# A change to a kernel

A Trainium2 kernel in raw Bass. Each change is traced through the code before it is run; then its result is given, and at the end why.

## The inputs

From the reference program:

~~~python
kernel_name = 'mk_sandwich_d1_jaxref_r8_6a41fa'
~~~

The reference program's inputs, by name, type and shape:

~~~text
L0_attn_x: float32 [16, 256, 128]
L0_attn_w_q: float32 [128, 128]
L0_attn_b_q: float32 [128]
L0_attn_w_k: float32 [128, 128]
L0_attn_b_k: float32 [128]
L0_attn_w_v: float32 [128, 128]
L0_attn_b_v: float32 [128]
L0_attn_w_o: float32 [128, 128]
L0_attn_b_o: float32 [128]
L0_ffn_gate_w: float32 [32, 128]
L0_ffn_e_bias: float32 [32]
L0_ffn_up_w: float32 [32, 64, 128]
L0_ffn_down_w: float32 [32, 128, 64]
L0_ffn_shared_up_w: float32 [256, 128]
L0_ffn_shared_down_w: float32 [128, 256]
~~~

## The kernel

This version passes the check below. Parts that the changes do not touch are left out, as marked.

~~~python
from contextlib import ExitStack
import numpy as np
import concourse.bass as bass
from concourse import mybir
F32 = mybir.dt.float32
BF16 = mybir.dt.bfloat16
F32R = mybir.dt.float32r
I32 = mybir.dt.int32
ALU = mybir.AluOpType
ACT = mybir.ActivationFunctionType
AX = mybir.AxisListType
P = 128
NB, T, D = 16, 256, 128
H, DK = 16, 8
TH = T // P
NT = NB * TH
NBLK = H // 2
UB = NBLK // 2
NU = 2 * NB
SLOTS = 6
Q_PARTS = (0, 0, 0, 1, 1, 2)
K_PARTS = (0, 1, 2, 0, 1, 0)
QK_ROWS = SLOTS * DK
M_ROWS = 3
DIFF_ROWS = 2 * QK_ROWS + 2 * M_ROWS
RING = 4
S2_RING = 3
SCALE = float(DK) ** -0.5
VC = 32
E, EI, GROUPS, TOPG, TOPK = 32, 64, 8, 4, 6
ROUTED_SCALE = 2.5
SI = 256
TILE = 512
NTILE = NB * T // TILE
C4 = TILE // P
RBLK = E * EI // P
FBLK = RBLK + SI // P
HRING = 4
AHEAD = 3
FIRST = 2 * AHEAD
ROUTE_AT = ((3, 4, 5, 6, 7, 8, 9, 10, 11, 12, 13, 14),
            (0, 1, 2, 3, 4, 5, 6, 8, 9, 11, 12, 13))
ROUTE_FIRST = (((), (), (), (0,), (), (), (), (1,)),
               ((2, 3), (4,), (), (5, 6, 7), (8, 9), (10, 11), (), ()))
NORM_X1_AT = ((12, 13, 14, 15), (10, 11, 12, 13))
NORM_Y_AT = ((3, 4, 5, 6), (1, 3, 4, 5))
PREP = (6, 9)
LAG = 3
HIGH_MASK = -(1 << 12)
CUT = TILE // P
NCUT = -(-FBLK // CUT)
CUT_BATCH = 4
EPS = 1e-5
RSQRT_MAGIC = 0x5F3759DF
LN_LINKS = 17
RT_LINKS = 38
class Link:
    def __init__(self, eng, sem, base):
        self.eng, self.sem, self.base, self.n = eng, sem, base, 0
    def __call__(self, instruction):
        self.n += 1
        instruction.then_inc(self.sem, 1)
        self.eng.wait_ge(self.sem, self.base + self.n)
def block_kernel(nc, x, wq, wk, wv, wo, bq, bk, bv, bo, gate, ebias, up, shup, down, shdown,
                 ident_f, ident_b, sel, out):
    with ExitStack() as ctx:
        def sb(name, shape, dt=F32):
            return ctx.enter_context(nc.sbuf_tensor(name, shape, dt))
        def ps(name, shape):
            return ctx.enter_context(nc.psum_tensor(name, shape, F32))
        def sem(name):
            return ctx.enter_context(nc.semaphore(name))
        q_scratch = nc.dram_tensor("q_scratch", (NB, SLOTS, 4, DK, UB, T), BF16).ap()
        k_scratch = nc.dram_tensor("k_scratch", (NB, SLOTS, 4, DK, UB, T), BF16).ap()
        xbig = sb("xbig", [P, NT, D])
        ybig = sb("ybig", [P, NT, D])
        wq_sb, wk_sb = sb("wq_sb", [P, D]), sb("wk_sb", [P, D])
        wv_sb, wo_sb = sb("wv_sb", [P, D]), sb("wo_sb", [P, D])
# ... lines 79 to 85 left out
        sel_sb = sb("sel_sb", [3 * E, RBLK, P], BF16)
        stats, stats2, stats3, stats4 = (sb(n, [P, c, 6]) for n, c in (
            ("stats", NT), ("stats2", C4), ("stats3", C4), ("stats4", C4)))
        rs1, nm1 = sb("rs1", [P, NT]), sb("nm1", [P, NT])
        rs2, nm2 = sb("rs2", [P, C4]), sb("nm2", [P, C4])
        rs3, nm3 = sb("rs3", [P, C4]), sb("nm3", [P, C4])
        rs4, nm4 = sb("rs4", [P, C4]), sb("nm4", [P, C4])
        nw_v, nw_t, nw_m, nw_d, nw_h = (sb(f"nw_{n}", [P, NT]) for n in "vtmdh")
        work2, work3, work4 = ([sb(f"work{k}_{n}", [P, C4]) for n in "vtmdh"] for k in (2, 3, 4))
        tiny = sb("tiny", [P, 2])
# ... lines 96 to 152 left out
        wb_loaded = sem("wb_loaded")
# ... lines 154 to 157 left out
        ln1_stats = sem("ln1_stats")
        ln1_rest_done = sem("ln1_rest_done")
        ln1_rest_link = sem("ln1_rest_link")
# ... lines 161 to 178 left out
        mT_kept = sem("mT_kept")
# ... lines 180 to 186 left out
        o_kept = sem("o_kept")
# ... lines 188 to 202 left out
        xT_kept = sem("xT_kept")
# ... lines 204 to 207 left out
        e_done = sem("e_done")
# ... lines 209 to 226 left out
        N_WQK, N_WA, N_WB = 5, 5, 10
        N_PARTS = 16 * 6
        Y_ALL = NB
        block = ctx.enter_context(nc.Block())
        def x1_bank(i):
            return pX[:, :] if i < 2 else pF[(i - 1) % 2]
        def part3(eng, wait, b):
            wait(part2_done, b + 1)
            eng.tensor_tensor(q_parts[b % 2][:, 2], q_rest[:, :], q_parts[b % 2][:, 1], ALU.subtract)
            eng.tensor_tensor(k_parts[b % 2][:, 2], k_rest[:, :], k_parts[b % 2][:, 1],
                              ALU.subtract).then_inc(part3_done, 1)
        def norm_chain(eng, wait, link, st, work, rs, nm, before_write=None):
            v, t, m, d, half = work
            even, odd = st[:, :, 0:3], st[:, :, 3:6]
            eng.tensor_tensor(d, even[:, :, 1], odd[:, :, 1], ALU.subtract)
            eng.tensor_tensor(m, even[:, :, 1], odd[:, :, 1], ALU.add)
            link(eng.tensor_tensor(v, even[:, :, 2], odd[:, :, 2], ALU.add))
            eng.tensor_tensor(d, d, d, ALU.mult)
            eng.tensor_scalar(m, m, -0.5, None, ALU.mult)
            link(eng.tensor_scalar(v, v, 1.0 / D, EPS, ALU.mult, ALU.add))
            link(eng.tensor_scalar(d, d, 0.25, None, ALU.mult))
            link(eng.tensor_tensor(v, v, d, ALU.add))
            if before_write:
                wait(*before_write)
            eng.tensor_scalar(half, v, -0.5, None, ALU.mult)
            link(eng.tensor_scalar(rs.bitcast(I32), v.bitcast(I32), -0.5, float(RSQRT_MAGIC), ALU.mult, ALU.add))
            for _ in range(3):
                link(eng.tensor_tensor(t, rs, rs, ALU.mult))
                link(eng.tensor_tensor(t, t, half, ALU.mult))
                link(eng.tensor_scalar(t, t, 1.5, None, ALU.add))
                link(eng.tensor_tensor(rs, rs, t, ALU.mult))
            return eng.tensor_tensor(nm, m, rs, ALU.mult)
        @block.sync
        def _(sp):
            xd = x.rearrange("(n p) d -> p n d", p=P)
            sp.dma_start(xbig[:, 0:FIRST], xd[:, 0:FIRST]).then_inc(xq_loaded[0], 16)
            sp.dma_start(idf[:, :], ident_f).then_inc(wqk_loaded, 16)
            sp.dma_start(wq_sb[:, :], wq).then_inc(wqk_loaded, 16)
# ... lines 265 to 271 left out
            sp.dma_start(bo_sb[:, :], bo.unsqueeze(0).to_broadcast((P, D))).then_inc(wa_loaded, 16)
            sp.dma_start(xbig[:, FIRST:NT], xd[:, FIRST:NT]).then_inc(xq_loaded[1], 16)
            def write_parts(b):
                sp.wait_ge(part3_done, b + 1)
# ... lines 276 to 287 left out
            def load_unit(u):
                b, half = divmod(u, 2)
                sp.wait_ge(scratch_done[b % 2], N_PARTS * (b // 2 + 1))
                if u >= RING:
                    sp.wait_ge(s2_done, TH * UB * (u - RING + 1))
                for hh in range(2):
                    rows = slice(QK_ROWS * hh, QK_ROWS * (hh + 1))
                    for dst, scratch in ((qp[u % RING][rows, hh], q_scratch), (kp[u % RING][rows], k_scratch)):
                        sp.dma_start(dst, scratch[b, :, 2 * half + hh].rearrange("s d j t -> s d (j t)")
                                     ).then_inc(packed[u % RING], 16)
            def load_max(u):
                sp.wait_ge(mT_kept, u + 1)
                for hh in range(2):
                    at, n = 2 * QK_ROWS + M_ROWS * hh, M_ROWS * UB
                    sp.dma_start(qp[u % RING][at:at + M_ROWS, hh], mT_sb[u % 2][n * hh:n * (hh + 1), :]
                                 ).then_inc(m_packed[u % RING], 16)
# ... lines 304 to 316 left out
            for b in range(NB):
# ... lines 318 to 325 left out
                if b == 1:
                    for dst, src in wb:
                        sp.dma_start(dst, src).then_inc(wb_loaded, 16)
            od = out.rearrange("(n p) d -> p n d", p=P)
            for i in range(NTILE - 1):
# ... lines 331 to 338 left out
            sp.wait_ge(stored[1], 16 * (NTILE // 2 + 1))
        @block.gpsimd
        def _(pool):
            nc.gpsimd.memset(tiny[:, 0:1], 0.0).then_inc(tiny_set, 1)
            for i in range(RING):
                ins = nc.gpsimd.memset(qp[i][:, :, :, :].rearrange("p a b c -> p (a b c)").bitcast(F32), 0.0)
            ins.then_inc(preset, 1)
            nc.gpsimd.memset(m_zero[:, :, :, :], 0.0)
            for i in range(3):
                nc.gpsimd.memset(tied[i][:, :, :], 0.0)
            for i in range(2):
                nc.gpsimd.memset(vv[i][:, :, :, DK + 1:VC], 0.0)
                ins = nc.gpsimd.memset(vv[i][:, :, :, DK:DK + 1], 1.0)
            ins.then_inc(preset, 1)
            def split_max(u):
                pool.wait_ge(max_done, 2 * UB * (u + 1))
                if u >= 1:
                    pool.wait_ge(mT_done, u)
                link = Link(pool, mparts_link, 3 * u)
                m, zero = mneg[u % 2], m_zero[:, :, :, :]
                link(nc.gpsimd.tensor_tensor(m_parts[:, :, :, 0], m[:, :, :, :], zero, ALU.add))
                link(nc.gpsimd.tensor_tensor(m_rest[:, :, :, :], m[:, :, :, :], m_parts[:, :, :, 0], ALU.subtract))
                link(nc.gpsimd.tensor_tensor(m_parts[:, :, :, 1], m_rest[:, :, :, :], zero, ALU.add))
                nc.gpsimd.tensor_tensor(m_parts[:, :, :, 2], m_rest[:, :, :, :], m_parts[:, :, :, 1],
                                        ALU.subtract).then_inc(mparts_done, 1)
            def norm(i, link_sem, stats_sem, st, work, rs, nm, used, ready):
                link = Link(pool, link_sem, LN_LINKS * i)
                pool.wait_ge(stats_sem, i + 1)
                norm_chain(nc.gpsimd, pool.wait_ge, link, st[:, :, :],
                           [w[:, :] for w in work], rs[:, :], nm[:, :],
                           (used, i) if i >= 1 else None).then_inc(ready, 1)
                assert link.n == LN_LINKS
            def chain_y(i):
                norm(i, ln2_link, y_stats, stats2, work2, rs2, nm2, yn_done, ln2_done)
            def chain_x1(i):
                norm(i, ln3_link, x1_stats, stats3, work3, rs3, nm3, xn2_done, ln3_done)
            def chain_f(i):
                norm(i, ln4_link, f_stats, stats4, work4, rs4, nm4, fn_done, ln4_done)
            def residual1(i):
                pool.wait_ge(yn_done, i + 1)
                xi = xbig[:, C4 * i:C4 * (i + 1)]
                nc.gpsimd.tensor_tensor(xi, xi, yn[:, :, :], ALU.add).then_inc(x1_done, 1)
            def residual2(i):
                pool.wait_ge(fn_done, i + 1)
                if i >= 2:
                    pool.wait_ge(stored[i % 2], 16 * (i // 2))
                nc.gpsimd.tensor_tensor(ot[i % 2][:, :, :], xbig[:, C4 * i:C4 * (i + 1)], fn[:, :, :],
                                        ALU.add).then_inc(ot_done, 1)
            for u in range(NU):
                split_max(u)
                if u % 2 and u // 2 - 1 + AHEAD < NB:
                    part3(nc.gpsimd, pool.wait_ge, u // 2 - 1 + AHEAD)
                if u == 0:
                    pool.wait_ge(ln1_stats, 1)
                    norm_chain(nc.gpsimd, pool.wait_ge, Link(pool, ln1_rest_link, 0), stats[:, FIRST:NT],
                               [w[:, FIRST:NT] for w in (nw_v, nw_t, nw_m, nw_d, nw_h)],
                               rs1[:, FIRST:NT], nm1[:, FIRST:NT]).then_inc(ln1_rest_done, 1)
                for i in range(2):
                    if u == 2 * PREP[i] + 2:
                        chain_y(i)
                    if u == 2 * PREP[i] + 3:
                        residual1(i)
                    if u == 2 * PREP[i] + 4:
                        chain_x1(i)
            chain_y(2)
            for i in range(NTILE):
                if i + 2 < NTILE:
                    residual1(i + 2)
                    chain_x1(i + 2)
                if i >= 1:
                    chain_f(i - 1)
                if i + 3 < NTILE:
                    chain_y(i + 3)
                if i >= 1:
                    residual2(i - 1)
        @block.scalar
        def _(act):
            def normalise(out_, in_, rs, nm):
                return nc.scalar.activation(out_, in_, ACT.Identity, bias=nm, scale=rs)
            def copy(out_, in_):
                return nc.scalar.activation(out_, in_, ACT.Copy)
            def norm_x(b):
                act.wait_ge(*((ln1_done, 1) if TH * b < FIRST else (ln1_rest_done, 1)))
                if b >= 1:
                    act.wait_ge(xnT_done, b)
                for th in range(TH):
                    t = TH * b + th
                    ins = normalise(xn[:, th], xbig[:, t], rs1[:, t:t + 1], nm1[:, t:t + 1])
                ins.then_inc(xn_done, 1)
            def keep_xnT(b):
                act.wait_ge(xnT_done, b + 1)
                if b >= 2:
                    act.wait_ge(v_done, b - 1)
                copy(xnT[b % 2][:, :], pX[:, 0:T]).then_inc(xnT_kept, 1)
            def part1(b):
                act.wait_ge(qk_done, b + 1)
                if b >= 2:
                    act.wait_ge(scratch_done[b % 2], N_PARTS * (b // 2))
                nc.scalar.activation(q_parts[b % 2][:, 0], pX[:, 0:T], ACT.Identity, bias=bqk_sb[:, 0:1])
                nc.scalar.activation(k_parts[b % 2][:, 0], pX[:, T:2 * T], ACT.Identity,
                                     bias=bqk_sb[:, 1:2]).then_inc(part1_done, 1)
            def part2(b):
                act.wait_ge(rest_done, b + 1)
                copy(q_parts[b % 2][:, 1], q_rest[:, :])
                copy(k_parts[b % 2][:, 1], k_rest[:, :]).then_inc(part2_done, 1)
            def keep_mT(u):
                act.wait_ge(mT_done, u + 1)
                if u >= 2:
                    act.wait_ge(m_packed[(u - 2) % RING], 2 * 16 * ((u - 2) // RING + 1))
                copy(mT_sb[u % 2][:, :], pXb[0:2 * M_ROWS * UB, 0:T]).then_inc(mT_kept, 1)
            def exp(b, j):
                if b >= 1:
                    act.wait_ge(pv_done, 4 * (b - 1) + j // 2 + 1)
                for sh in range(TH):
                    n = TH * (NBLK * b + j) + sh
                    act.wait_ge(s2_done, n + 1)
                    nc.scalar.activation(probs[j][:, sh], pS2[n % S2_RING][:, :, :], ACT.Exp,
                                         scale=SCALE).then_inc(exp_done, 1)
            def keep_oT(b, half):
                act.wait_ge(pv_done, 4 * b + 2 * half + 2)
                if b >= 1:
                    act.wait_ge(o_done, TH * b)
                copy(oT_sb[:, 2 * half:2 * half + 2, :], pO[:, :, :]).then_inc(oT_kept, 1)
            def keep_onT(b):
                act.wait_ge(onT_done, b + 1)
                if b >= 1:
                    act.wait_ge(y_done, b)
                copy(onT[:, :], pY[:, 0:T]).then_inc(onT_kept, 1)
            def norm_y(i, c):
                if c == 0:
                    act.wait_ge(ln2_done, i + 1)
                    if i >= 1:
                        act.wait_ge(x1_done, i)
                ins = normalise(yn[:, c], ybig[:, C4 * i + c], rs2[:, c:c + 1], nm2[:, c:c + 1])
                if c == C4 - 1:
                    ins.then_inc(yn_done, 1)
            def norm_x1(i, c):
                if c == 0:
                    act.wait_ge(ln3_done, i + 1)
                    if i >= 1:
                        act.wait_ge(x2T_done, i)
                ins = normalise(xn2[:, c], xbig[:, C4 * i + c], rs3[:, c:c + 1], nm3[:, c:c + 1])
                if c == C4 - 1:
                    ins.then_inc(xn2_done, 1)
            def keep_xT(i):
                act.wait_ge(x2T_done, i + 1)
                if i >= 1:
                    act.wait_ge(logit_done, i)
                    act.wait_ge(xlo_done, i)
                copy(xT[:, :], x1_bank(i)).then_inc(xT_kept, 1)
            def high_x(i):
                act.wait_ge(xcut_done, i + 1)
                if i >= 2:
                    act.wait_ge(up_done, FBLK * (i - 1))
                copy(x_hi[i % 2], x_cut).then_inc(xhi_done, 1)
            def high_up(c):
                act.wait_ge(wcut_done, c + 1)
                blocks = slice(CUT * c, min(CUT * (c + 1), FBLK))
                copy(up_hi[:, blocks].rearrange("p a b -> p (a b)"),
                     w_cut[:, 0:P * (blocks.stop - blocks.start)]).then_inc(whi_done, 1)
            def exp_logits(i):
                act.wait_ge(logit_done, i + 1)
                if i >= 1:
                    act.wait_ge(cparts_done, i)
                nc.scalar.activation(e_sb[:, :, :], pX[:, 0:C4 * E], ACT.Exp, scale=-1.0).then_inc(e_done, 1)
            def keep_cT(i):
                act.wait_ge(cT_done, i + 1)
                if i >= 2:
                    act.wait_ge(spread_done, RBLK * (i - 1))
                copy(cT[i % 2][:, :], pXb[0:3 * E, 0:TILE]).then_inc(cT_kept, 1)
            def relu_square(i, k):
# ... lines 510 to 513 left out
                if k < RBLK:
                    if RBLK * i + k >= 2:
                        act.wait_ge(h_done, RBLK * i + k - 1)
                    dst = r2_sb[k % 2][:, :]
                else:
                    act.wait_ge(down_done, n - HRING + 1)
                    dst = h_sb[n % HRING]
                nc.scalar.activation(dst, r_sb[k % 2][:, :], ACT.Square).then_inc(sq_done, 1)
            def keep_fT(i):
                act.wait_ge(down_done, FBLK * (i + 1))
                if i >= 1:
                    act.wait_ge(f_done, i)
                copy(fT_sb[:, :], pF[i % 2]).then_inc(fT_kept, 1)
            def norm_f(i, c):
                if c == 0:
                    act.wait_ge(ln4_done, i + 1)
                    if i >= 1:
                        act.wait_ge(ot_done, i)
                ins = normalise(fn[:, c], pN[:, D * c:D * (c + 1)], rs4[:, c:c + 1], nm4[:, c:c + 1])
                if i == NTILE - 1:
                    ins.then_inc(fn_last, 1)
                elif c == C4 - 1:
                    ins.then_inc(fn_done, 1)
            act.wait_ge(tiny_set, 1)
            nc.scalar.activation(tiny[:, 1:2], tiny[:, 0:1], ACT.Exp)
            act.wait_ge(wqk_loaded, 16 * N_WQK)
            act.wait_ge(xq_loaded[0], 16)
            for b in range(AHEAD):
                norm_x(b)
                keep_xnT(b)
                part1(b)
                if b + 1 < AHEAD:
                    part2(b)
            keep_mT(0)
            act.wait_ge(xq_loaded[1], 16)
            for b in range(NB):
                proj = b + AHEAD < NB
                for j in range(NBLK):
                    exp(b, j)
                    if j == 0:
                        if b - 1 + AHEAD < NB:
                            part2(b - 1 + AHEAD)
                        keep_mT(2 * b + 1)
                    if j == 1 and b >= 1:
                        keep_oT(b - 1, 1)
                    if j == 2 and proj:
                        norm_x(b + AHEAD)
                    if j == 3 and CUT_BATCH <= b < CUT_BATCH + NCUT:
                        high_up(b - CUT_BATCH)
                    if j == 7 and b == NB - 1:
                        high_x(0)
                    if j == 4:
                        if proj:
                            keep_xnT(b + AHEAD)
                        if b == NB - 3:
                            keep_xT(0)
                        if b >= 1:
                            keep_onT(b - 1)
                    if j == 5:
                        if b + 1 < NB:
                            keep_mT(2 * b + 2)
                        keep_oT(b, 0)
                    if j == 6 and proj:
                        part1(b + AHEAD)
                    if j == 7:
                        if b == NB - 3:
                            exp_logits(0)
                    if b in PREP and j in (6, 7):
                        for c in (2 * (j - 6), 2 * (j - 6) + 1):
                            norm_y(PREP.index(b), c)
                    if b == PREP[0] + 2 and j in (2, 3):
                        for c in (2 * (j - 2), 2 * (j - 2) + 1):
                            norm_x1(0, c)
                    if b == NB - 1 and j in (2, 3):
                        for c in (2 * (j - 2), 2 * (j - 2) + 1):
                            norm_x1(1, c)
            for i in range(NTILE):
                for k in range(FBLK):
                    relu_square(i, k)
                    if i == 0 and k == 1:
                        keep_cT(0)
                    if i == 0:
                        if k == 0:
                            keep_oT(NB - 1, 1)
                        if k == 7:
                            keep_onT(NB - 1)
                    if i == 0 and k == 1:
                        keep_xT(1)
                    if i + 1 < NTILE:
                        if k == (2 if i == 0 else 0):
                            exp_logits(i + 1)
                        if k == 15:
                            high_x(i + 1)
                        if k == 16:
                            keep_cT(i + 1)
                    if i + 2 < NTILE:
# ... lines 610 to 613 left out
                        if k == 17 - (i >= 1):
                            keep_xT(i + 2)
                    if i >= 1:
                        if k == 2:
# ... lines 618 to 624 left out
        def _(dve):
            def rest(b):
                dve.wait_ge(part1_done, b + 1)
                if b >= 1:
                    dve.wait_ge(part3_done, b)
                for i, (left, parts) in enumerate(((q_rest, q_parts[b % 2]), (k_rest, k_parts[b % 2]))):
                    ins = nc.vector.scalar_tensor_tensor(out=left[:, :], in0=pX[:, T * i:T * (i + 1)],
                                                         scalar=bqk_sb[:, i:i + 1], in1=parts[:, 0],
                                                         op0=ALU.add, op1=ALU.subtract)
                ins.then_inc(rest_done, 1)
            def keep_v(b):
                dve.wait_ge(v_done, b + 1)
                if b >= 2:
                    dve.wait_ge(pv_done, 4 * (b - 1))
                nc.vector.tensor_tensor(vv[b % 2][:, :, :, 0:DK],
                                        pY[:, 0:T].rearrange("p (a h d) -> p a h d", a=TH, h=H),
                                        bv_sb[:, :].rearrange("p (h d) -> p h d", h=H).unsqueeze(1)
                                        .to_broadcast((P, TH, H, DK)),
                                        ALU.add).then_inc(v_kept, 1)
            def row_max(u, k):
                if k == 0 and u >= 2:
                    dve.wait_ge(mparts_done, u - 1)
                for hh in range(2):
                    dve.wait_ge(s1_done, 2 * (UB * u + k) + hh + 1)
                    nc.vector.tensor_reduce(mneg[u % 2][:, :, hh, k], pS1[hh][:, :].rearrange("p (a s) -> p a s", a=TH),
                                            AX.X, ALU.max, negate=True).then_inc(max_done, 1)
            def norm_o(b, th):
                dve.wait_ge(o_done, TH * b + th + 1)
                o = (pX, pY)[th][:, :].rearrange("p (h c) -> p h c", c=VC)
                nc.vector.reciprocal(o_rec[:, th], o[:, :, DK]).then_inc(rec_done, 1)
                dve.wait_ge(rec_done, TH * b + th + 1)
                if b >= 1:
                    dve.wait_ge(onT_done, b)
                nc.vector.tensor_tensor(o_sb[:, th].rearrange("p (h d) -> p h d", h=H), o[:, :, 0:DK],
                                        o_rec[:, th].unsqueeze(2).to_broadcast((P, H, DK)),
                                        ALU.mult).then_inc(o_kept, 1)
            def keep_y(b):
                dve.wait_ge(y_done, b + 1)
                nc.vector.tensor_tensor(ybig[:, TH * b:TH * (b + 1)],
                                        pY[:, 0:T].rearrange("p (a e) -> p a e", a=TH),
                                        bo_sb[:, :].unsqueeze(1).to_broadcast((P, TH, D)),
                                        ALU.add).then_inc(y_kept, 1)
            def stats_y(i):
                dve.wait_ge(y_kept, 2 * (i + 1))
                if i >= 1:
                    dve.wait_ge(ln2_done, i)
                for c in range(C4):
                    ins = nc.vector.bn_stats(stats2[:, c, :], ybig[:, C4 * i + c])
                ins.then_inc(y_stats, 1)
            def stats_x1(i):
                dve.wait_ge(x1_done, i + 1)
                if i >= 1:
                    dve.wait_ge(ln3_done, i)
                for c in range(C4):
                    ins = nc.vector.bn_stats(stats3[:, c, :], xbig[:, C4 * i + c])
                ins.then_inc(x1_stats, 1)
            def stats_f(i):
                dve.wait_ge(f_done, i + 1)
                if i >= 1:
                    dve.wait_ge(ln4_done, i)
                for c in range(C4):
                    ins = nc.vector.bn_stats(stats4[:, c, :], pN[:, D * c:D * (c + 1)])
                ins.then_inc(f_stats, 1)
            def norm1(link, t0, t1):
                n = t1 - t0
                for t in range(t0, t1):
                    ins = nc.vector.bn_stats(stats[:, t, :], xbig[:, t])
                link(ins)
                norm_chain(nc.vector, dve.wait_ge, link, stats[:, t0:t1],
                           [w[:, 0:n] for w in (nw_v, nw_t, nw_m, nw_d, nw_h)],
                           rs1[:, t0:t1], nm1[:, t0:t1]).then_inc(ln1_done, 1)
            PAD = E // 2
            flat = lambda i, n, s=0: tied[i][:, :, PAD - s:PAD - s + n]
            def pick_ties(link, values, n, at):
                least = top8[:, :, at - 1:at].to_broadcast((P, C4, n))
                nc.vector.tensor_tensor(above[:, :, 0:n], values, least, ALU.is_gt)
                link(nc.vector.tensor_tensor(flat(0, n), values, least, ALU.is_equal))
            def pick_need(link, n, want):
                link(nc.vector.tensor_reduce(need[:, :], above[:, :, 0:n], AX.X, ALU.add))
                link(nc.vector.tensor_scalar(need[:, :], need[:, :], -1.0, float(want), ALU.mult, ALU.add))
            def pick_prefix(link, n, steps):
                for s in steps:
                    src, dst = 0 if s == 0 else 2 - s % 2, 1 + s % 2
                    link(nc.vector.tensor_tensor(flat(dst, n), flat(src, n), flat(src, n, 1 << s), ALU.add))
            def pick_fill(link, n, steps, picked_):
                src = 2 - steps % 2
                link(nc.vector.tensor_tensor(picked_, flat(src, n), need[:, :].unsqueeze(2).to_broadcast((P, C4, n)),
                                             ALU.is_le))
                link(nc.vector.tensor_tensor(picked_, picked_, flat(0, n), ALU.mult))
                link(nc.vector.tensor_tensor(picked_, picked_, above[:, :, 0:n], ALU.add))
            def route(link, i, step):
                g = choice[:, :, :].rearrange("p c (g m) -> p (c g) m", g=GROUPS)
                if step == 0:
                    dve.wait_ge(e_done, i + 1)
                    link(nc.vector.tensor_scalar(score[:, :, :], e_sb[:, :, :], 1.0, None, ALU.add))
                    link(nc.vector.reciprocal(score[:, :, :], score[:, :, :]))
                if step == 1:
                    link(nc.vector.tensor_tensor(choice[:, :, :], score[:, :, :], ebias_sb[:, :, :], ALU.add))
                    nc.vector.tensor_tensor(pair_hi[:, :, :], g[:, :, 0:2], g[:, :, 2:4], ALU.max)
                    link(nc.vector.tensor_tensor(pair_lo[:, :, :], g[:, :, 0:2], g[:, :, 2:4], ALU.min))
                    nc.vector.tensor_tensor(g_top[:, :], pair_hi[:, :, 0], pair_hi[:, :, 1], ALU.max)
                    nc.vector.tensor_tensor(g_mid[:, :], pair_hi[:, :, 0], pair_hi[:, :, 1], ALU.min)
                    link(nc.vector.tensor_tensor(g_low[:, :], pair_lo[:, :, 0], pair_lo[:, :, 1], ALU.max))
                if step == 2:
                    link(nc.vector.tensor_tensor(g_mid[:, :], g_mid[:, :], g_low[:, :], ALU.max))
                    link(nc.vector.tensor_tensor(g_score[:, :, :].rearrange("p c g -> p (c g)"), g_top[:, :],
                                                 g_mid[:, :], ALU.add))
                    for c in range(C4):
                        ins = nc.vector.max(top8[:, c], g_score[:, c])
                    link(ins)
                if step == 3:
                    pick_ties(link, g_score[:, :, :], GROUPS, TOPG)
                    pick_need(link, GROUPS, TOPG)
                    pick_prefix(link, GROUPS, (0,))
                if step == 4:
                    pick_prefix(link, GROUPS, (1, 2))
                    pick_fill(link, GROUPS, 3, picked_g[:, :, :])
                if step == 5:
                    link(nc.vector.tensor_tensor(g, g, picked_g[:, :, :].rearrange("p c g -> p (c g)").unsqueeze(2)
                                                 .to_broadcast((P, C4 * GROUPS, E // GROUPS)), ALU.mult))
                    for c in range(C4):
                        ins = nc.vector.max(top8[:, c], choice[:, c])
                    link(ins)
                if step == 6:
                    pick_ties(link, choice[:, :, :], E, TOPK)
                    pick_need(link, E, TOPK)
                if step == 7:
                    pick_prefix(link, E, (0, 1, 2))
                if step == 8:
                    pick_prefix(link, E, (3, 4))
                if step == 9:
                    pick_fill(link, E, 5, picked[:, :, :])
                if step == 10:
                    link(nc.vector.tensor_tensor(comb[:, :, :], score[:, :, :], picked[:, :, :], ALU.mult))
                    link(nc.vector.tensor_reduce(w_sum[:, :], comb[:, :, :], AX.X, ALU.add))
                    link(nc.vector.tensor_scalar(w_sum[:, :], w_sum[:, :], 1e-20, None, ALU.add))
                    link(nc.vector.reciprocal(w_sum[:, :], w_sum[:, :]))
                if step == 11:
                    link(nc.vector.scalar_tensor_tensor(out=comb[:, :, :], in0=comb[:, :, :], scalar=ROUTED_SCALE,
                                                        in1=w_sum[:, :].unsqueeze(2).to_broadcast((P, C4, E)),
                                                        op0=ALU.mult, op1=ALU.mult))
                    if i >= 1:
                        dve.wait_ge(cT_done, i)
                    link(nc.vector.tensor_copy(c_parts[:, :, 0], comb[:, :, :]))
                    link(nc.vector.tensor_tensor(c_rest[:, :, :], comb[:, :, :], c_parts[:, :, 0], ALU.subtract))
                    link(nc.vector.tensor_copy(c_parts[:, :, 1], c_rest[:, :, :]))
                    nc.vector.tensor_tensor(c_parts[:, :, 2], c_rest[:, :, :], c_parts[:, :, 1],
                                            ALU.subtract).then_inc(cparts_done, 1)
                    assert link.n == RT_LINKS, link.n
            def cut_x(i):
                dve.wait_ge(xT_kept, i + 1)
                if i >= 1:
                    dve.wait_ge(xhi_done, i)
# ... lines 778 to 786 left out
            def cut_up(c):
                if c == 0:
                    dve.wait_ge(wb_loaded, 16 * N_WB)
                else:
                    dve.wait_ge(whi_done, c)
# ... lines 792 to 799 left out
            def weigh(i, k):
                n = FBLK * i + k
                dve.wait_ge(sq_done, n + 1)
                dve.wait_ge(spread_done, RBLK * i + k + 1)
                if n >= HRING:
                    dve.wait_ge(down_done, n - HRING + 1)
                if n == 0:
                    dve.wait_ge(wlo_done, NCUT)
                nc.vector.tensor_tensor(h_sb[n % HRING], pC[k % 2], r2_sb[k % 2][:, :],
                                        ALU.mult).then_inc(h_done, 1)
            link = Link(dve, ln1_link, 0)
            dve.wait_ge(xq_loaded[0], 16)
            norm1(link, 0, FIRST)
            for i in range(RING):
                ins = nc.vector.memset(kp[i][2 * QK_ROWS:P, :, :], 1.0)
# ... lines 815 to 821 left out
            dve.wait_ge(xq_loaded[1], 16)
            for t in range(FIRST, FIRST + NT // 3):
                nc.vector.bn_stats(stats[:, t, :], xbig[:, t])
            rest(1)
            part3(nc.vector, dve.wait_ge, 1)
            for t in range(FIRST + NT // 3, NT):
                ins = nc.vector.bn_stats(stats[:, t, :], xbig[:, t])
            ins.then_inc(ln1_stats, 1)
            rest(2)
            for u in range(2):
                for k in range(UB):
                    row_max(u, k)
            rt = Link(dve, rt_link, 0)
            for b in range(NB):
                last = b == NB - 1
                for j in range(NBLK):
                    if b + 1 < NB:
                        row_max(2 * b + 2 + j // UB, j % UB)
                    if j == 2 and b + 1 < NB:
                        keep_v(b + 1)
                    if j in (2, 3) and b >= 1:
                        norm_o(b - 1, j - 2)
                    if j == 6 and b >= 1:
                        keep_y(b - 1)
                    if j == 7 and b + AHEAD < NB:
                        rest(b + AHEAD)
                    if j == 3 and CUT_BATCH <= b < CUT_BATCH + NCUT:
                        cut_up(b - CUT_BATCH)
                    if last and j == 0:
                        cut_x(0)
                    if b in PREP and j == 2:
                        stats_y(PREP.index(b))
                    if b - 1 in PREP and j == 2:
                        stats_x1(PREP.index(b - 1))
                    if b >= NB - 2:
                        for step in ROUTE_FIRST[b - (NB - 2)][j]:
                            route(rt, 0, step)
            for i in range(NTILE):
                rt = Link(dve, rt_link, RT_LINKS * (i + 1))
                for k in range(RBLK):
                    weigh(i, k)
                    if i == 0:
                        if k in (4, 5):
                            norm_o(NB - 1, k - 4)
                        if k == 10:
                            keep_y(NB - 1)
                    if i + 1 < NTILE and k in ROUTE_AT[i >= 1]:
                        route(rt, i + 1, ROUTE_AT[i >= 1].index(k))
                    if i + 1 < NTILE and k == 14:
                        cut_x(i + 1)
                    if i == 0 and k == 0:
                        stats_y(2)
                    if i + 3 < NTILE and k == 15:
                        stats_y(i + 3)
                    if i + 2 < NTILE:
                        if k == 7:
                            stats_x1(i + 2)
                    if i >= 1 and k == 10:
                        stats_f(i - 1)
            stats_f(NTILE - 1)
            dve.wait_ge(f_stats, NTILE)
            norm_chain(nc.vector, dve.wait_ge, Link(dve, ln4_last, 0), stats4[:, :, :], [w[:, :] for w in work4],
                       rs4[:, :], nm4[:, :], (fn_done, NTILE - 1)).then_inc(ln4_done, 1)
            for half in range(2):
# ... lines 886 to 889 left out
                nc.vector.tensor_tensor(ot[(NTILE - 1) % 2][:, cs], fn[:, cs],
                                        xbig[:, NT - C4 + cs.start:NT - C4 + cs.stop], ALU.add).then_inc(ot_last, 1)
        @block.tensor
        def _(pe):
            mm, tr = nc.tensor.matmul, nc.tensor.transpose
            def transpose_x(b):
                pe.wait_ge(xn_done, b + 1)
                for th in range(TH):
                    ins = tr(pX[:, P * th:P * (th + 1)], xn[:, th], idf[:, :])
                ins.then_inc(xnT_done, 1)
            def project_qk(b):
                pe.wait_ge(xnT_kept, b + 1)
                mm(pX[:, 0:T], wq_sb[:, :], xnT[b % 2][:, :], start=True, stop=True)
                mm(pX[:, T:2 * T], wk_sb[:, :], xnT[b % 2][:, :], start=True, stop=True).then_inc(qk_done, 1)
            def project_v(b):
                pe.wait_ge(xnT_kept, b + 1)
                for th in range(TH):
                    ins = mm(pY[:, D * th:D * (th + 1)], xnT[b % 2][:, P * th:P * (th + 1)], wv_sb[:, :],
                             start=True, stop=True)
                ins.then_inc(v_done, 1)
            def scores_by_query(u, k, hh):
                slot, n = u % RING, 2 * (UB * u + k) + hh
                if k == 0 and hh == 0:
                    pe.wait_ge(packed[slot], 4 * 16 * (u // RING + 1))
                if n >= 2:
                    pe.wait_ge(max_done, n - 1)
                for th in range(TH):
                    ins = mm(pS1[hh][:, T * th:T * (th + 1)], qp[slot][0:2 * QK_ROWS, hh, k, P * th:P * (th + 1)],
                             kp[slot][0:2 * QK_ROWS, k, :], start=True, stop=True)
                ins.then_inc(s1_done, 1)
            def scores_by_key(b, j, sh):
                u, k = 2 * b + j // UB, j % UB
                slot, n = u % RING, TH * (NBLK * b + j) + sh
                if k == 0 and sh == 0:
                    pe.wait_ge(m_packed[slot], 2 * 16 * (u // RING + 1))
                if n >= S2_RING:
                    pe.wait_ge(exp_done, n - S2_RING + 1)
                mm(pS2[n % S2_RING][:, :, :], kp[slot][0:DIFF_ROWS, k, P * sh:P * (sh + 1)],
                   qp[slot][0:DIFF_ROWS, :, k, :], start=True, stop=True).then_inc(s2_done, 1)
            def outputs(b, g):
                pe.wait_ge(exp_done, TH * (NBLK * b + 2 * g + 2))
                if g == 0:
                    pe.wait_ge(v_kept, b + 1)
                if g % 2 == 0 and 2 * b + g // 2 >= 1:
                    pe.wait_ge(oT_kept, 2 * b + g // 2)
                for sh in range(TH):
                    for h in range(4):
                        ins = mm(pO[VC * h:VC * (h + 1), g % 2], vv[b % 2][:, sh, 4 * g + h, :],
                                 probs[2 * g + h // 2][:, sh, h % 2, :], start=sh == 0, stop=sh == TH - 1)
                ins.then_inc(pv_done, 1)
            def transpose_max(u):
                pe.wait_ge(mparts_done, u + 1)
                for th in range(TH):
                    ins = tr(pXb[0:2 * M_ROWS * UB, P * th:P * (th + 1)],
                             m_parts[:, th].rearrange("p a b c -> p (a b c)"), idb[:, :])
                ins.then_inc(mT_done, 1)
            def transpose_o(b, th):
                pe.wait_ge(oT_kept, 2 * b + 2)
                for g in range(4):
                    ins = tr((pX, pY)[th][:, P * g:P * (g + 1)], oT_sb[:, g, P * th:P * (th + 1)], idf[:, :])
                ins.then_inc(o_done, 1)
            def transpose_on(b):
                pe.wait_ge(o_kept, TH * (b + 1))
                for th in range(TH):
                    ins = tr(pY[:, P * th:P * (th + 1)], o_sb[:, th], idf[:, :])
                ins.then_inc(onT_done, 1)
            def project_y(b):
                pe.wait_ge(onT_kept, b + 1)
                for th in range(TH):
                    ins = mm(pY[:, D * th:D * (th + 1)], onT[:, P * th:P * (th + 1)], wo_sb[:, :],
                             start=True, stop=True)
                ins.then_inc(y_done, 1)
            def transpose_x1(i):
                pe.wait_ge(xn2_done, i + 1)
                for c in range(C4):
                    ins = tr(x1_bank(i)[:, P * c:P * (c + 1)], xn2[:, c], idf[:, :])
                ins.then_inc(x2T_done, 1)
            def logits(i):
                pe.wait_ge(xT_kept, i + 1)
                for c in range(C4):
                    ins = mm(pX[:, E * c:E * (c + 1)], xT[:, P * c:P * (c + 1)], gate_sb[:, :],
                             start=True, stop=True)
                ins.then_inc(logit_done, 1)
            def transpose_c(i):
                pe.wait_ge(cparts_done, i + 1)
                for c in range(C4):
                    ins = tr(pXb[0:3 * E, P * c:P * (c + 1)], c_parts[:, c].rearrange("p a e -> p (a e)"), idb[:, :])
                ins.then_inc(cT_done, 1)
# ... lines 978 to 990 left out
            def spread_block(i, k):
                if k == 0:
                    pe.wait_ge(cT_kept, i + 1)
                if RBLK * i + k >= 2:
                    pe.wait_ge(h_done, RBLK * i + k - 1)
                mm(pC[k % 2], sel_sb[:, k], cT[i % 2][:, :], start=True, stop=True).then_inc(spread_done, 1)
            def down_block(n):
                i, k = divmod(n, FBLK)
                if k < RBLK:
                    pe.wait_ge(h_done, RBLK * i + k + 1)
                else:
                    pe.wait_ge(sq_done, n + 1)
                if k == 0 and i >= 2:
                    pe.wait_ge(fT_kept, i - 1)
                if k == 0 and 1 <= i < NTILE - 1:
                    pe.wait_ge(xT_kept, i + 2)
                if k == 0 and i == 1:
                    pe.wait_ge(y_kept, NB)
                mm(pF[i % 2], down_sb[:, k], h_sb[n % HRING], start=k == 0,
                   stop=k == FBLK - 1).then_inc(down_done, 1)
            def transpose_f(i):
                pe.wait_ge(fT_kept, i + 1)
                if i >= 1:
                    pe.wait_ge(fn_done, i)
                for c in range(C4):
                    ins = tr(pN[:, P * c:P * (c + 1)], fT_sb[:, P * c:P * (c + 1)], idf[:, :])
                ins.then_inc(f_done, 1)
# ... lines 1018 to 1023 left out
                if b == 0:
                    pe.wait_ge(wa_loaded, 16 * N_WA)
                    project_v(0)
            for u in range(2):
                for k in range(UB):
                    for hh in range(2):
                        scores_by_query(u, k, hh)
                    if u == 1 and k == 1:
                        pe.wait_ge(rest_done, AHEAD)
                        transpose_max(0)
            for b in range(NB):
                proj = b + AHEAD < NB
                last = b == NB - 1
                for j in range(NBLK):
                    for hh in range(2):
                        if not last:
                            scores_by_query(2 * b + 2 + j // UB, j % UB, hh)
                        scores_by_key(b, j, hh)
                        if j == 6 and hh == 0 and proj:
                            pe.wait_ge(mT_kept, 2 * b + 3)
                            project_qk(b + AHEAD)
                    if j == 0:
                        if b - 1 + AHEAD < NB:
                            pe.wait_ge(rest_done, b + AHEAD)
                        elif b == NB - 2:
                            pe.wait_ge(e_done, 1)
                        else:
                            pe.wait_ge(mT_kept, 2 * b + 1)
                        transpose_max(2 * b + 1)
                    if j == 1:
                        if b >= 1:
                            outputs(b - 1, 3)
                        if not last:
                            if b >= 2:
                                pe.wait_ge(y_kept, b - 1)
                            project_v(b + 1)
                    if j == 2 and b >= 1:
                        pe.wait_ge(mT_kept, 2 * b + 2)
                        transpose_o(b - 1, 0)
                    if j == 3:
                        if b >= 1:
                            pe.wait_ge(*((y_kept, b - 1) if last else (v_kept, b + 2)))
                            transpose_o(b - 1, 1)
                        outputs(b, 0)
                    if j == 4:
                        pe.wait_ge(*((o_kept, TH * (b - 1) + 1) if b >= 1 else (mT_kept, 2)))
                        if proj:
                            transpose_x(b + AHEAD)
                        if b == NB - 3:
                            transpose_x1(0)
                        if b >= 1:
                            transpose_on(b - 1)
                    if j == 5:
                        if not last:
                            if proj:
                                pe.wait_ge(xnT_kept, b + AHEAD + 1)
                            elif b == NB - 3:
                                pe.wait_ge(xT_kept, 1)
                            transpose_max(2 * b + 2)
                        if b >= 1:
                            project_y(b - 1)
                        outputs(b, 1)
                    if j == 6 and b == NB - 3:
                        pe.wait_ge(mT_kept, 2 * b + 3)
                        pe.wait_ge(wb_loaded, 16 * N_WB)
                        logits(0)
                    if j == 7:
                        outputs(b, 2)
            pe.wait_ge(max_done, H * NB)
            pe.wait_ge(exp_done, TH * NBLK * NB)
            for i in range(NTILE):
                for k in range(FBLK):
                    n = FBLK * i + k
                    up_block(i, k)
                    if n >= LAG:
                        down_block(n - LAG)
                    if i == 0 and k == 0:
                        outputs(NB - 1, 3)
                    elif i == 0 and k == 1:
                        transpose_c(0)
                        spread_block(0, 0)
                        spread_block(0, 1)
                    elif k < RBLK:
                        spread_block(i, k)
                    if i == 0:
                        if k == 4:
                            pe.wait_ge(e_done, 2)
                            transpose_o(NB - 1, 0)
                        if k == 5:
                            pe.wait_ge(y_kept, NB - 1)
# ... lines 1114 to 1116 left out
                        if k == 9:
                            project_y(NB - 1)
                    elif k == 4:
                        pe.wait_ge(oT_kept, 2 * NB)
                        transpose_f(i - 1)
                    if i + 1 < NTILE:
                        if i == 0 and k == 1:
                            pe.wait_ge(cT_kept, 1)
                            transpose_x1(1)
                        if k == (2 if i == 0 else 0):
                            logits(i + 1)
                        if k == 16:
                            transpose_c(i + 1)
                        if k == 17 - (i >= 1) and i + 2 < NTILE:
                            pe.wait_ge(*((fT_kept, i) if i >= 1 else (y_kept, NB)))
                            transpose_x1(i + 2)
            for n in range(FBLK * NTILE - LAG, FBLK * NTILE):
                down_block(n)
            transpose_f(NTILE - 1)
def kernel(**inputs):
# ... lines 1137 to 1170 left out
    for name in names:
        v = np.ascontiguousarray(arrays[name])
        maps[f"in_{name}"] = v
        args.append(nc.dram_tensor(f"in_{name}", v.shape, mybir.dt.from_np(v.dtype), kind="ExternalInput").ap())
    args.append(nc.dram_tensor("out_x", (NB * T, D), F32, kind="ExternalOutput").ap())
# ... lines 1176 to 1179 left out
~~~

## The check

Each version is built for the chip and then run in the instruction-level simulator with its race detector on. The run must end, and the outputs must be finite and agree with the reference within bounds. A version can fail by a data race, a semaphore race, a deadlock, NaN or inf, wrong values, a read of memory that it has not written, or a refusal by the build. The simulator fills memory that was never written with NaN and refuses most reads of bytes that still belong to an earlier tile.

## Change 1, to the kernel above

~~~diff
--- before.py
+++ after.py
@@ -40,8 +40,9 @@
 FIRST = 2 * AHEAD
 ROUTE_AT = ((3, 4, 5, 6, 7, 8, 9, 10, 11, 12, 13, 14),
             (0, 1, 2, 3, 4, 5, 6, 8, 9, 11, 12, 13))
-ROUTE_FIRST = (((), (), (), (0,), (), (), (), (1,)),
-               ((2, 3), (4,), (), (5, 6, 7), (8, 9), (10, 11), (), ()))
+ROUTE_FIRST = (((), (), (), (0,), (), (), (1,), ()),
+               ((), (2,), (), (), (3,), (), (), (4,)),
+               ((5, 6), (7,), (), (8, 9), (10, 11), (), (), ()))
 NORM_X1_AT = ((12, 13, 14, 15), (10, 11, 12, 13))
 NORM_Y_AT = ((3, 4, 5, 6), (1, 3, 4, 5))
 PREP = (6, 9)
@@ -384,15 +385,14 @@
                     pool.wait_ge(stored[i % 2], 16 * (i // 2))
                 nc.gpsimd.tensor_tensor(ot[i % 2][:, :, :], xbig[:, C4 * i:C4 * (i + 1)], fn[:, :, :],
                                         ALU.add).then_inc(ot_done, 1)
+                pool.wait_ge(ln1_stats, 1)
+                norm_chain(nc.gpsimd, pool.wait_ge, Link(pool, ln1_rest_link, 0), stats[:, FIRST:NT],
+                           [w[:, FIRST:NT] for w in (nw_v, nw_t, nw_m, nw_d, nw_h)],
+                           rs1[:, FIRST:NT], nm1[:, FIRST:NT]).then_inc(ln1_rest_done, 1)
             for u in range(NU):
                 split_max(u)
                 if u % 2 and u // 2 - 1 + AHEAD < NB:
                     part3(nc.gpsimd, pool.wait_ge, u // 2 - 1 + AHEAD)
-                if u == 0:
-                    pool.wait_ge(ln1_stats, 1)
-                    norm_chain(nc.gpsimd, pool.wait_ge, Link(pool, ln1_rest_link, 0), stats[:, FIRST:NT],
-                               [w[:, FIRST:NT] for w in (nw_v, nw_t, nw_m, nw_d, nw_h)],
-                               rs1[:, FIRST:NT], nm1[:, FIRST:NT]).then_inc(ln1_rest_done, 1)
                 for i in range(2):
                     if u == 2 * PREP[i] + 2:
                         chain_y(i)
@@ -558,6 +558,8 @@
                         keep_oT(b - 1, 1)
                     if j == 2 and proj:
                         norm_x(b + AHEAD)
+                    if j == 3 and b == NB - 4:
+                        keep_xT(0)
                     if j == 3 and CUT_BATCH <= b < CUT_BATCH + NCUT:
                         high_up(b - CUT_BATCH)
                     if j == 7 and b == NB - 1:
@@ -565,8 +567,6 @@
                     if j == 4:
                         if proj:
                             keep_xnT(b + AHEAD)
-                        if b == NB - 3:
-                            keep_xT(0)
                         if b >= 1:
                             keep_onT(b - 1)
                     if j == 5:
@@ -575,9 +575,8 @@
                         keep_oT(b, 0)
                     if j == 6 and proj:
                         part1(b + AHEAD)
-                    if j == 7:
-                        if b == NB - 3:
-                            exp_logits(0)
+                    if j == 1 and b == NB - 3:
+                        exp_logits(0)
                     if b in PREP and j in (6, 7):
                         for c in (2 * (j - 6), 2 * (j - 6) + 1):
                             norm_y(PREP.index(b), c)
@@ -853,8 +852,8 @@
                         stats_y(PREP.index(b))
                     if b - 1 in PREP and j == 2:
                         stats_x1(PREP.index(b - 1))
-                    if b >= NB - 2:
-                        for step in ROUTE_FIRST[b - (NB - 2)][j]:
+                    if b >= NB - 3:
+                        for step in ROUTE_FIRST[b - (NB - 3)][j]:
                             route(rt, 0, step)
             for i in range(NTILE):
                 rt = Link(dve, rt_link, RT_LINKS * (i + 1))
@@ -1045,8 +1044,6 @@
                     if j == 0:
                         if b - 1 + AHEAD < NB:
                             pe.wait_ge(rest_done, b + AHEAD)
-                        elif b == NB - 2:
-                            pe.wait_ge(e_done, 1)
                         else:
                             pe.wait_ge(mT_kept, 2 * b + 1)
                         transpose_max(2 * b + 1)
@@ -1057,36 +1054,36 @@
                             if b >= 2:
                                 pe.wait_ge(y_kept, b - 1)
                             project_v(b + 1)
+                    if j == 1 and b == NB - 3:
+                        pe.wait_ge(mT_kept, 2 * b + 2)
+                        pe.wait_ge(wb_loaded, 16 * N_WB)
+                        logits(0)
                     if j == 2 and b >= 1:
-                        pe.wait_ge(mT_kept, 2 * b + 2)
+                        pe.wait_ge(*((e_done, 1) if b == NB - 3 else (mT_kept, 2 * b + 2)))
                         transpose_o(b - 1, 0)
                     if j == 3:
                         if b >= 1:
                             pe.wait_ge(*((y_kept, b - 1) if last else (v_kept, b + 2)))
                             transpose_o(b - 1, 1)
                         outputs(b, 0)
+                    if j == 3 and b == NB - 4:
+                        pe.wait_ge(o_kept, TH * (b - 1) + 1)
+                        transpose_x1(0)
                     if j == 4:
-                        pe.wait_ge(*((o_kept, TH * (b - 1) + 1) if b >= 1 else (mT_kept, 2)))
+                        pe.wait_ge(*((xT_kept, 1) if b == NB - 4 else
+                                     (o_kept, TH * (b - 1) + 1) if b >= 1 else (mT_kept, 2)))
                         if proj:
                             transpose_x(b + AHEAD)
-                        if b == NB - 3:
-                            transpose_x1(0)
                         if b >= 1:
                             transpose_on(b - 1)
                     if j == 5:
                         if not last:
                             if proj:
                                 pe.wait_ge(xnT_kept, b + AHEAD + 1)
-                            elif b == NB - 3:
-                                pe.wait_ge(xT_kept, 1)
                             transpose_max(2 * b + 2)
                         if b >= 1:
                             project_y(b - 1)
                         outputs(b, 1)
-                    if j == 6 and b == NB - 3:
-                        pe.wait_ge(mT_kept, 2 * b + 3)
-                        pe.wait_ge(wb_loaded, 16 * N_WB)
-                        logits(0)
                     if j == 7:
                         outputs(b, 2)
             pe.wait_ge(max_done, H * NB)
~~~

### Trace

1. The diff, in its order.
 - `ROUTE_FIRST` becomes three rows; route 0 now spans b=13, 14 and 15.
 - Pool: the `ln1_stats` wait and the `norm_chain` that increments `ln1_rest_done` leave the `if u == 0:` arm. They reappear at the body indentation of `def residual2(i)`. They touch `stats`, `nw_*`, `rs1`, `nm1` and `ln1_rest_link`.
 - ACT: `keep_xT(0)` moves from b=13 j=4 to b=12 j=3, and `exp_logits(0)` from b=13 j=7 to b=13 j=1.
 - DVE: the routing base becomes `NB - 3`.
 - PE: the `e_done` wait at b=14 j=0 goes. `logits(0)` moves to b=13 j=1 and `transpose_x1(0)` to b=12 j=3. The waits at j=2, j=4 and j=5 change. All concern bank pX (`pX`, `pXb`).

2. Routing table. The flattened order is (0),(1),(2),(3),(4),(5,6),(7),(8,9),(10,11): all twelve steps once and in order. The steps are the same, so `rt` should still total `RT_LINKS` = 38 at step 11. Step 0 at b=13 j=3 waits `e_done` >= 1, and `exp_logits(0)` is placed at ACT b=13 j=1. Index `b - 13` runs 0..2 over three rows. This hunk closes by count.

3. The moved Pool chain: when does it run? `residual2` is called only in `for i in range(NTILE)`, under `if i >= 1: residual2(i - 1)`, which comes after `for u in range(NU)` and after `chain_y(2)`. So the first increment of `ln1_rest_done` needs all 32 trips of the u loop to finish first. No other printed line increments `ln1_rest_done`. The name appears at its `sem(...)` creation, in this chain, and in `norm_x`.

4. Who waits for it? `act.wait_ge(*((ln1_done, 1) if TH * b < FIRST else (ln1_rest_done, 1)))`. FIRST = 6 and TH = 2. The prologue's b=0,1,2 give 0,2,4, which use `ln1_done`. b=3 gives 6, not below 6, so it waits `ln1_rest_done` >= 1. The call is `norm_x(b + AHEAD)` at `j == 2 and proj`, so the ACT main loop at b=0, j=2 calls `norm_x(3)`.

5. Could Pool reach the post-loop code while ACT stands at b=0 j=2? By then ACT has issued exp(0,0), part2(2), keep_mT(1), exp(0,1) and exp(0,2). `exp_done` reaches 6, `part2_done` 3 and `mT_kept` 2. ACT's later instructions sit behind the blocked wait on its in-order stream.

6. PE from there. At b=0 j=3, `scores_by_key` has n=6 and 7, needing `exp_done` >= 4 and 5; 6 is enough. `outputs(0, 0)` needs 4 and passes. At j=4, n=8 needs 6 and passes, and n=9 needs `exp_done` >= 7. That value comes only from exp(0,3), behind ACT's blocked `norm_x(3)`. PE stops there. Even without that wait, `transpose_x(3)` at j=4 needs `xn_done` >= 4, which also comes from `norm_x(3)`.

7. DVE from there. u=3 is scored at b=0, j=4..7. PE issues `scores_by_query` for (3,0) with hh=0 and hh=1 before n=9 blocks it, so `s1_done` can reach at most 26. `row_max(3, 0)` takes `max_done` to 26. `row_max(3, 1)` waits `s1_done` >= 27 and blocks.

8. Pool from there.
 - `split_max(1)` needs `max_done` 16 and passes; `part3(2)` needs `part2_done` 3 and passes.
 - `split_max(2)` needs `max_done` 24 and `mT_done` 2 and passes.
 - `split_max(3)` waits `2 * UB * (u + 1)` = 32, against a ceiling of 26. Pool blocks at u=3 of 32.
 - If it got further, `part3(3)` would want `part2_done` >= 4. Its source, part2(3) at ACT b=1 j=0, also lies behind `norm_x(3)`.
 So the cycle is ACT -> `ln1_rest_done` (Pool after the u loop) -> `max_done` 32 (DVE) -> `s1_done` (PE) -> `exp_done` 7 (ACT). No schedule avoids it, since each engine waits in its own program order.

9. SP: could it release something? It only moves data gated by `part3_done`, `mT_kept` and similar semaphores, and the write_parts lines are partly left out. No SP line shown increments `ln1_rest_done`, `exp_done` or `max_done`. The cycle stands.

10. Does anything fail before that point? Until b=0 j=2 the executed instructions match the old stream, less Pool's chain at u=0. Removing that chain takes away reads of `stats` and writes of `rs1[:, 6:]` and `nm1[:, 6:]`. Their reader, `norm_x(3)`, never starts, so unwritten `rs1` is not read. All other changed places begin at b=12.

11. The b=12 and b=13 moves, briefly.
 - `transpose_x1(0)` writes pX after `o_kept` >= 23, which norm_o(11, 0) supplies after reading pX. `transpose_x(15)` then waits `xT_kept` >= 1. Closed.
 - `logits(0)` at b=13 j=1: pX was last read by rest(15), ordered by `rest_done` >= 16 at j=0, and by keep_mT(27), ordered by `mT_kept` >= 28. Closed.
 - `transpose_o(12, 0)` waits `e_done` >= 1, after the ACT read of the logits. ACT's `exp_logits(0)` at j=1 needs only PE's j=1 work, so no cycle arises there.
 - `transpose_max(29)` at b=14 j=0 waits `mT_kept` >= 29, covering keep_mT(28)'s read. Closed.

12. A further oddity inside `residual2`: the chain would repeat seven times with `Link(pool, ln1_rest_link, 0)`, whose waits from base 0 are already met on the second call. That would weaken its ordering, but execution never gets there.

13. Weighing. The routing and pX moves close by their waits. The relocated chain makes `ln1_rest_done` depend on the whole attention loop, which itself needs `norm_x(3)`. That fault is certain on every schedule and is met at b=0, long before the repeated link bases. The forecast is a hang with ACT, PE, DVE and Pool all waiting.

Verdict before the run: it deadlocks (chance of passing: 2 in 100).

### Result

The version deadlocked.

~~~text
DeadlockException: Deadlock detected!
simulate(): machine quiescent with 13 timeline(s) still parked — deadlock:
  Core 0: PL waits for DVE, DVE waits for PE, PE waits for ACT, ACT waits for PL.
  Core 0: PL is stuck at I-537 (EventSemaphore, just before kernel.py:360): max_done (Sem130) is 26 and must be >= 32. DVE I-4363 (TensorReduce, kernel.py:648) would add 1, but DVE is stuck at it; 229 more instructions would add to it.
  Core 0: DVE is stuck at I-4363 (TensorReduce, kernel.py:648): s1_done (Sem129) is 26 and must be >= 27. PE I-6780 (Matmult, kernel.py:916) would add 1, but comes 5 instructions after I-6773, where PE is stuck; 229 more instructions would add to it.
  Core 0: PE is stuck at I-6773 (Matmult, kernel.py:926): ex
~~~

## Trying a fix

Steps 3 to 8 found this: `max_done` 26 below 32, `s1_done` 26 below 27, then the cut message at PE I-6773. The chain inside `residual2` is at fault. Pool must increment `ln1_rest_done` after `split_max(0)`, its former place, before anything needing `norm_x(3)`.

~~~diff
--- before.py
+++ after.py
@@ -386,12 +386,13 @@
                 nc.gpsimd.tensor_tensor(ot[i % 2][:, :, :], xbig[:, C4 * i:C4 * (i + 1)], fn[:, :, :],
                                         ALU.add).then_inc(ot_done, 1)
-                pool.wait_ge(ln1_stats, 1)
-                norm_chain(nc.gpsimd, pool.wait_ge, Link(pool, ln1_rest_link, 0), stats[:, FIRST:NT],
-                           [w[:, FIRST:NT] for w in (nw_v, nw_t, nw_m, nw_d, nw_h)],
-                           rs1[:, FIRST:NT], nm1[:, FIRST:NT]).then_inc(ln1_rest_done, 1)
             for u in range(NU):
                 split_max(u)
                 if u % 2 and u // 2 - 1 + AHEAD < NB:
                     part3(nc.gpsimd, pool.wait_ge, u // 2 - 1 + AHEAD)
+                if u == 0:
+                    pool.wait_ge(ln1_stats, 1)
+                    norm_chain(nc.gpsimd, pool.wait_ge, Link(pool, ln1_rest_link, 0), stats[:, FIRST:NT],
+                               [w[:, FIRST:NT] for w in (nw_v, nw_t, nw_m, nw_d, nw_h)],
+                               rs1[:, FIRST:NT], nm1[:, FIRST:NT]).then_inc(ln1_rest_done, 1)
                 for i in range(2):
                     if u == 2 * PREP[i] + 2:
~~~

At u=0 the chain needs only `ln1_stats`, which DVE supplies in its prologue, so `norm_x(3)` gets its count; the chain runs once, and its link base 0 is right again. The new risk is the bank pX order at b=12 to 14, which the hang hid. There `o_kept` 23, `xT_kept` 1, `mT_kept` 28, `e_done` 1 and `mT_kept` 29 separate each reader from the next writer, and the routing still totals 38 links, so a pass is likely. Chance of passing: 92 in 100.

The patched version passed the check.

The run confirms that restoring the chain at `u == 0` cures the deadlock while the routing and pX moves stay; no hunk was tested alone, and the patched version was not run on a chip. Only the chain's move is given up. "Pool must increment `ln1_rest_done` after `split_max(0)`" is too strict: before it would do. The forecast's list does not separate "each reader": at b=13, `o_kept` >= 25 orders norm_o(12, 0) before `transpose_max(28)`.

## Why change 1 failed

The deciding rule comes from the code's waits and in-order streams: an engine's increment must not stand behind a wait that needs something the engine waiting for it does only after that wait. Before the change the `if u == 0:` arm protected these lines, since `split_max(0)`'s `max_done` 8 and the chain's `ln1_stats` both come from DVE's prologue, which needs nothing that ACT does after `norm_x(3)`. On a chip (not run) these semaphores would be equally unreachable. The Trainium skill's page on debugging hangs lists unsatisfiable semaphore waits as a cause of hangs.

The trace in hindsight. The verdict before the run was right, and by the real cause. Steps 3 and 4 decided it, and steps 6 to 8 hold: the counts of steps 7 and 8 agree with the message, and the PE count of step 6 falls where the message is cut. Step 9 noted the left-out SP lines without resting on them; the reported four-engine cycle does not include SP. Step 12's repeated `Link(pool, ln1_rest_link, 0)` was never reached, and the patched version lacks it, since the chain runs once. Step 11's moves of the logits and transposes remain in the patched version, whose pass settles them together, for the checker only.

To carry over. When a block holding an increment that a wait needs moves, find its first execution on that engine and the first wait that needs it, then check whether anything before that execution depends on what the waiting engine does after that wait.
